# A change to a kernel

A Trainium2 kernel in raw Bass. Each change is traced through the code before it is run; then its result is given, and at the end why.

## The inputs

The reference program's inputs, by name, type and shape:

~~~text
x: float32 [3125, 256]
src: int32 [103125]
dst: int32 [103125]
edge_attr_8: float32 [103125, 8]
edge_weight: float32 [103125]
L0_gnn_Wq: float32 [256, 256]
L0_gnn_Wk: float32 [256, 256]
L0_gnn_Wv: float32 [256, 256]
L0_gnn_Wo: float32 [256, 256]
L0_ffn_router_w1: float32 [256, 128]
L0_ffn_router_b1: float32 [128]
L0_ffn_router_w2: float32 [128, 6]
L0_ffn_router_b2: float32 [6]
L0_ffn_expert_w1: float32 [6, 256, 256]
L0_ffn_expert_b1: float32 [6, 256]
L0_ffn_expert_w2: float32 [6, 256, 256]
L0_ffn_expert_b2: float32 [6, 256]
L0_ffn_expert_w3: float32 [6, 256, 256]
L0_ffn_expert_b3: float32 [6, 256]
L1_gnn_weight: float32 [256, 256]
L1_gnn_attn_l: float32 [4, 64]
L1_gnn_attn_r: float32 [4, 64]
L1_ffn_Wr: float32 [256, 8]
L1_ffn_br: float32 [8]
L1_ffn_W1: float32 [8, 256, 256]
L1_ffn_b1: float32 [8, 256]
L1_ffn_g1: float32 [8, 256]
L1_ffn_be1: float32 [8, 256]
L1_ffn_m1: float32 [8, 256]
L1_ffn_v1: float32 [8, 256]
L1_ffn_W2: float32 [8, 256, 256]
L1_ffn_b2: float32 [8, 256]
L1_ffn_g2: float32 [8, 256]
L1_ffn_be2: float32 [8, 256]
L1_ffn_m2: float32 [8, 256]
L1_ffn_v2: float32 [8, 256]
L1_ffn_Wo: float32 [8, 256, 256]
L1_ffn_bo: float32 [8, 256]
L2_gnn_W: float32 [2, 128, 256]
L2_gnn_b: float32 [2, 128]
L2_gnn_a: float32 [2, 256]
L2_ffn_weight: float32 [256, 256]
L2_ffn_bias: float32 [256]
L3_gnn_W: float32 [256, 256]
L3_gnn_b: float32 [256]
L3_ffn_gamma: float32 [256]
L3_ffn_beta: float32 [256]
L3_ffn_Wr: float32 [256, 8]
L3_ffn_br: float32 [8]
L3_ffn_W1: float32 [8, 256, 512]
L3_ffn_b1: float32 [8, 512]
L3_ffn_W2: float32 [8, 512, 256]
L3_ffn_b2: float32 [8, 256]
~~~

## The kernel

This version passes the check below. Parts that the changes do not touch are left out, as marked.

~~~python
import concourse.bass as bass
from concourse import mybir
from contextlib import ExitStack
fp32 = mybir.dt.float32
i32 = mybir.dt.int32
bf16 = mybir.dt.bfloat16
ALU = mybir.AluOpType
ACT = mybir.ActivationFunctionType
AX = mybir.AxisListType
P = 128
N = 3125
F = 256
E = 103125
TILES = -(-N // P)
NP = TILES * P
GROUP = 5
GROUPS = TILES // GROUP
# ... lines 18 to 22 left out
    def sb(self, name, shape, dt=fp32):
        return self.ctx.enter_context(self.nc.sbuf_tensor(f"{self.name}_{name}", shape, dt))
    def ps(self, name, shape, dt=fp32):
        return self.ctx.enter_context(self.nc.psum_tensor(f"{self.name}_{name}", shape, dt))
    def sem(self, name):
        self.sems.append(self.nc.alloc_semaphore(f"{self.name}_{name}"))
        return self.sems[-1]
# ... lines 30 to 32 left out
def rows(dram, g, n):
    return dram[bass.ds(g * n, n), :].rearrange("(t p) d -> p t d", p=P)
def across(vector, n):
    return vector.rearrange("(a n) -> a n", a=1).to_broadcast([P, n])
# ... lines 37 to 68 stand in the diff
        xn_ready = s.sem("xn_ready")
        turned = s.sem("turned")
# ... lines 71 to 126 stand in the diff
                    add_more(pool)
# ... lines 128 to 215 stand in the diff
    deep = w2 is not None
    KC = 2 if deep else MB
    halves = [(0, 3), (3, GROUP)]
    routed = len(router) == 4
    with ExitStack() as ctx:
        s = Scope(nc, ctx, name)
        ident = s.sb("ident", [P, P])
# ... lines 223 to 244 left out
        stats = s.sb("stats", [P, GROUP, 6])
        mv = s.sb("mv", [P, GROUP, 2])
        std = s.sb("std", [P, GROUP])
        rstd = s.sb("rstd", [P, GROUP])
        xn = s.sb("xn", [P, GROUP, F])
        xT = s.sb("xT", [P, 2, GROUP * P])
# ... lines 251 to 255 left out
        before = s.sb("before", [P, Ex, Ex])
# ... lines 257 to 272 left out
        const_loaded = s.sem("const_loaded")
# ... lines 274 to 279 left out
        var_ready = s.sem("var_ready")
        std_ready = s.sem("std_ready")
        xn_ready = s.sem("xn_ready")
        turned = s.sem("turned")
        xT_ready = s.sem("xT_ready")
# ... lines 285 to 298 left out
        stored = s.sem("stored")
# ... lines 300 to 325 left out
        for to, of in by_feature:
# ... lines 327 to 583 left out
PAIR = 2 * P
REGION = NP + PAIR
def sparse_moe_phase(nc, name, ident_dram, before_dram, x_dram, out_dram, sorted_dram, result_dram, router, gate, w1, act_1, b1,
                     w2, b2, w3, b3, inner_norm=None):
    Ex, _, H = w1.shape
    MB = H // P
# ... lines 590 to 592 left out
    BLOCKS = TILES + Ex
# ... lines 594 to 598 left out
        ident = s.sb("ident", [P, P])
# ... lines 600 to 621 left out
        xn = s.sb("xn", [P, TILES, F])
        second = s.sb("second", [P, TILES, F])
        stats = s.sb("stats", [P, GROUP, 6])
        mv = s.sb("mv", [P, GROUP, 2])
        std = s.sb("std", [P, GROUP])
        rstd = s.sb("rstd", [P, GROUP])
# ... lines 628 to 643 left out
        place = s.sb("place", [P, 2, TILES])
# ... lines 645 to 664 left out
        xs = s.sb("xs", [P, 2, F])
        xT = s.sb("xT", [P, 2, PAIR])
# ... lines 667 to 674 left out
        const_loaded = s.sem("const_loaded")
# ... lines 676 to 679 left out
        var_ready = s.sem("var_ready")
        std_ready = s.sem("std_ready")
        xn_ready = s.sem("xn_ready")
        turned = s.sem("turned")
        xT_ready = s.sem("xT_ready")
# ... lines 685 to 708 left out
        stored = s.sem("stored")
# ... lines 710 to 723 left out
        def tiles_of(g):
            return slice(g * GROUP, (g + 1) * GROUP)
# ... lines 726 to 874 left out
                def turn():
                    for a in range(2):
                        for k in range(2):
                            c = k * PAIR + a * P
                            last = nc.tensor.transpose(pX[:, c:c + P], xs[:, a, k * P:(k + 1) * P], ident[:])
                    last.then_inc(xs_turned, 1)
# ... lines 881 to 1108 left out
R = 8
SETS = 4
SLOTS = 64
MAIN = SLOTS // R
ALL_TILES = TILES + 3
COLS = -(-E // P)
N_EXTRA, EXTRA_BASE = 0, 1
NODE, START, DEGREE, TARGET = 0, 1, 2, 3
def order_phase(nc, name, a, key_dram, order_dram, keys_dram, perm, counts, natural, place, main_bodies):
    BLOCK = 13
    BLOCKS = COLS // BLOCK
    assert BLOCKS * BLOCK == COLS and BLOCKS % 2 == 0
    with ExitStack() as ctx:
        s = Scope(nc, ctx, name)
        key = s.sb("key", [P, COLS], i32)
        part = s.sb("part", [P, COLS], i32)
        low = s.sb("low", [P, COLS], bf16)
        high = s.sb("high", [P, COLS], bf16)
# ... lines 1127 to 1130 left out
        before = s.sb("before", [P, P])
# ... lines 1132 to 1145 left out
        degf = s.sb("degf", [P, TILES])
# ... lines 1147 to 1153 left out
        const_loaded = s.sem("const_loaded")
        pool_set = s.sem("pool_set")
        zero_set = s.sem("zero_set")
        hot_ready = [s.sem(f"hot_ready{u}") for u in range(2)]
# ... lines 1158 to 1170 left out
        with nc.Block() as block:
# ... lines 1172 to 1220 left out
            def _(dve):
# ... lines 1222 to 1278 left out
                dve.tensor_copy(degf[:], perm[:, 0:TILES, DEGREE]).then_inc(degf_ready, 1)
# ... lines 1280 to 1303 left out
HEADS = 8
HD = F // HEADS
MSG = HEADS * (HD + 1)
STATE = MSG + HEADS
EDGE = 1 + HEADS
BIG = 1e30
SCALE = float(HD) ** 0.5
ALL_BODIES = TILES * MAIN + 2 * SETS + SETS
def find_edges(nc, s, perm, edges_dram, edges):
    slot = s.sb("edge_slot", [P, SLOTS])
    degree = s.sb("edge_degree", [P, TILES])
    pen = s.sb("edge_pen", [P, GROUP, SLOTS])
    slot_set = s.sem("edge_slot_set")
    edges_loaded = [s.sem(f"edges_loaded{g}") for g in range(GROUPS)]
    def gather(pool):
        pool.iota(slot[:], [[1, SLOTS]], base=0, channel_multiplier=0, allow_small_or_imprecise_dtypes=True)\
            .then_inc(slot_set, 1)
# ... lines 1321 to 1343 stand in the diff
        q = s.sb("q", [P, TILES, F])
        got = [s.sb(f"got{k}", [P, R, 2 * F]) for k in range(SETS)]
        index = [s.sb(f"index{k}", [P, R], i32) for k in range(SETS)]
        prod = [s.sb(f"prod{v}", [P, R, HEADS, HD + 1]) for v in range(2)]
# ... lines 1348 to 1352 left out
        ident = s.sb("ident", [P, P])
# ... lines 1354 to 1358 left out
        turn = s.sb("turn", [P, ALL_BODIES])
# ... lines 1360 to 1366 left out
        const_loaded = s.sem("const_loaded")
# ... lines 1368 to 1381 left out
        stored = s.sem("stored")
        all_stored = s.sem("all_stored")
        bias = edges[:].bitcast(fp32).rearrange("p t s c -> p (t s) c")
        source = edges[:].rearrange("p t s c -> p (t s) c")
        def group_count(eng):
            return eng.value_load(groups[0:1, 0:1], min_val=1, max_val=TILES * MAIN // SETS)
        with nc.Block() as block:
            @block.sync
            def _(sp):
                sp.dma_start(ident[:], a["ident"]).then_inc(const_loaded, 16)
                sp.wait_ge(plan_ready, 1)
                with sp.Fori(0, group_count(sp)) as g:
                    for k in range(SETS):
# ... lines 1395 to 1397 left out
                        sp.wait_ge(stored, 16 * b + 32)
                        sp.dma_start(state_dram[bass.ds(t * P, P), :], out[k % 2][:]).then_inc(stored, 16)
                sp.wait_ge(stored, group_count(sp) * (16 * SETS) + 32)
                sp.sem_inc(all_stored, 1)
            @block.gpsimd
            def _(pool):
                pool.iota(number[:], [[1, ALL_BODIES]], base=0, channel_multiplier=0, allow_small_or_imprecise_dtypes=True)
                pool.drain().then_inc(number_set, 1)
                for k in range(SETS):
                    pool.sem_inc(released[k], 1)
                pool.sem_inc(out_ready, 1)
                pool.sem_inc(stored, 32)
                for k in range(TILES):
                    pool.indirect_dma_start(out=q[:, k, :], out_offset=None, in_=q_dram,
                                            in_offset=rows_at(perm[:, k, NODE:NODE + 1])).then_inc(q_loaded, 16)
# ... lines 1413 to 1533 left out
def overflow_phase(nc, name, perm, counts, edges_dram, kv_dram, q_dram, state_dram):
    with ExitStack() as ctx:
# ... lines 1536 to 1543 left out
        pen = s.sb("pen", [P, 1])
        one_edge = s.sb("one_edge", [P, EDGE], i32)
        row = s.sb("row", [P, 2 * F])
        prod = s.sb("prod", [P, F])
        score = s.sb("score", [P, 2, HEADS])
        top = s.sb("top", [P, HEADS])
        weight = s.sb("weight", [P, 2, HEADS])
# ... lines 1551 to 1559 left out
        stored = s.sem("stored")
# ... lines 1561 to 1570 left out
        with nc.Block() as block:
            @block.gpsimd
            def _(pool):
                def tile(t, n, base):
# ... lines 1575 to 1579 left out
                    with pool.Fori(0, n * R) as i:
# ... lines 1581 to 1587 left out
                        pool.indirect_dma_start(out=row[:], out_offset=None, in_=kv_dram,
                                                in_offset=rows_at(one_edge[:, 0:1])).then_inc(row_loaded, 16)
                    pool.wait_ge(tile_done, t + 1)
                    pool.sem_inc(pool_waited, 1)
                    pool.dma_start(state_dram[bass.ds(t * P, P), :], state[:]).then_inc(stored, 16)
                    pool.wait_ge(stored, t * 16 + 16)
# ... lines 1594 to 1604 left out
            def _(dve):
                sums = state[:, 0:MSG].rearrange("p (h d) -> p h d", h=HEADS)
# ... lines 1607 to 1609 left out
                def tile(t, n, base):
# ... lines 1611 to 1620 left out
                    with dve.Fori(0, n * R) as i:
# ... lines 1622 to 1651 left out
                        dve.tensor_tensor(sums[:, :, HD], sums[:, :, HD], weight[:, 0, :], ALU.add)
                        dve.drain()
                    dve.drain().then_inc(tile_done, 1)
                slots(dve, tile)
def own_rows(nc, s, loaded, state_dram, place, natural):
    raw = s.sb("raw", [P, TILES, STATE])
    degree = s.sb("degree", [P, TILES])
    inv = s.sb("inv", [P, GROUP, HEADS])
# ... lines 1660 to 1673 stand in the diff
                          inv[:].rearrange("p t (h a) -> p t h a", a=1).to_broadcast([P, GROUP, HEADS, HD]), ALU.mult)
        dve.drain().then_inc(ready, 1)
    return gather, normalize
CAP = 3e38
# ... lines 1678 to 1730 stand in the diff
        ident = s.sb("ident", [P, P])
        ident16 = s.sb("ident16", [P, P], bf16)
        iota = s.sb("iota", [P, P])
        picked = s.sb("picked", [P, 3, 2, SLOTS])
        low_c = s.sb("low_c", [P, P])
# ... lines 1736 to 1743 stand in the diff
        p_pair = [s.ps(f"p_pair{v}", [P, 2, 512]) for v in range(2)]
        p_turn = [s.ps(f"p_turn{v}", [P, 1024], bf16) for v in range(2)]
        p_slot = s.ps("p_slot", [P, 512])
        const_loaded = s.sem("const_loaded")
        pool_set = s.sem("pool_set")
# ... lines 1749 to 1755 stand in the diff
        row_turned = s.sem("row_turned")
        row_read = s.sem("row_read")
        row_stored = s.sem("row_stored")
        slab_stored = s.sem("slab_stored")
        def all_pairs(eng, run):
            with eng.Fori(0, PAIRS // 2) as two:
# ... lines 1762 to 1765 left out
        with nc.Block() as block:
            @block.sync
            def _(sp):
                sp.dma_start(ident[:], a["ident"]).then_inc(const_loaded, 16)
                def store(i, v):
                    sp.wait_ge(pairs_read, i * CHUNKS + (CHUNKS + 2))
                    sp.dma_start(weight_slabs[bass.ds(i * 2, 2), :, :].rearrange("t p n -> p t n"),
                                 weight_slab[v][:].rearrange("p (t h) n -> p t (h n)", t=2)).then_inc(slab_stored, 16)
                    sp.wait_ge(row_read, i * TURNS + (TURNS + 1))
                    sp.dma_start(count_rows[bass.ds(i * (2 * P), 2 * P), :].rearrange("(t p) n -> p t n", p=P),
                                 count_row[:].rearrange("p (t n) -> p t n", t=2)).then_inc(row_stored, 16)
                all_pairs(sp, store)
                sp.wait_ge(slab_stored, 16 * PAIRS + 32)
                sp.wait_ge(row_stored, 16 * PAIRS + 16)
            @block.gpsimd
# ... lines 1781 to 1787 stand in the diff
            @block.vector
            def _(dve):
                dve.wait_ge(const_loaded, 16)
                dve.wait_ge(pool_set, 1)
                dve.tensor_copy(ident16[:], ident[:])
# ... lines 1793 to 1795 left out
                def across_tiles(v, n, m):
                    return v.rearrange("p (n a) -> p n a", a=1).to_broadcast([P, n, m])
                def counting(n, m):
                    return iota[:, 0:m].rearrange("p (a m) -> p a m", a=1).to_broadcast([P, n, m])
                def pick(i):
                    dve.tensor_copy(picked[:], slots[:, :, bass.ds(i * 2, 2), :]).then_inc(slots_picked, 1)
                def build(i, v):
                    dve.wait_ge(slots_turned, i + 1)
                    pick(i + 1)
# ... lines 1805 to 1822 stand in the diff
            @block.tensor
            def _(pe):
                pe.wait_ge(ident_ready, 1)
                def turn_slots(i):
                    pe.wait_ge(slots_picked, i + 1)
                    for j in range(3):
                        last = nc.tensor.transpose(p_slot[:, j * P:(j + 1) * P],
# ... lines 1830 to 1843 stand in the diff
                        pe.wait_ge(row_read, i * TURNS + max(t, 1))
                        for b in range(t * CHUNK, min(t * CHUNK + CHUNK, BOTH)):
                            last = nc.tensor.transpose(p_turn[t % 2][:, b % CHUNK * P:(b % CHUNK + 1) * P],
# ... lines 1847 to 1850 left out
            @block.scalar
            def _(act):
# ... lines 1853 to 1859 stand in the diff
                        act.activation(weight_slab[v][:, :, at].rearrange("p n (b r) -> p n b r", b=2),
                                       of[:, BOTH:2 * BOTH], ACT.Copy).then_inc(pairs_read, 1)
                    act.wait_ge(row_stored, i * 16 + 16)
                    for t in range(TURNS):
                        act.wait_ge(row_turned, i * TURNS + (t + 1))
                        b0, b1 = t * CHUNK, min(t * CHUNK + CHUNK, BOTH)
                        act.activation(count_row[:, b0 * P:b1 * P], p_turn[t % 2][:, 0:(b1 - b0) * P], ACT.Copy)\
                            .then_inc(row_read, 1)
                act.sem_inc(pairs_read, 2)
                all_pairs(act, read)
def spill_phase(nc, name, perm, counts, src_dram, weight_dram, count_table, weight_table):
    with ExitStack() as ctx:
# ... lines 1872 to 1875 left out
        part = s.sb("part", [P, 1], i32)
# ... lines 1877 to 1881 left out
        source = s.sb("source", [P, 1], i32)
        weight = s.sb("weight", [P, 1])
# ... lines 1884 to 1888 left out
        source_loaded = s.sem("source_loaded")
        weight_loaded = s.sem("weight_loaded")
# ... lines 1891 to 1893 left out
        def rows_at(ap):
            return bass.IndirectOffsetOnAxis(ap=ap, axis=0)
        def slots(eng, body):
# ... lines 1897 to 1905 left out
        with nc.Block() as block:
            @block.gpsimd
            def _(pool):
                def tile(t, n, base):
                    with pool.Fori(0, n * R) as i:
                        at = base * R + i + 1
                        pool.wait_ge(edge_ready, at)
                        pool.sem_inc(pool_waited, 1)
                        pool.indirect_dma_start(out=source[:], out_offset=None, in_=src_dram,
                                                in_offset=rows_at(edge[:, 0:1])).then_inc(source_loaded, 16)
                        pool.indirect_dma_start(out=weight[:], out_offset=None, in_=weight_dram,
                                                in_offset=rows_at(edge[:, 0:1])).then_inc(weight_loaded, 16)
                        pool.wait_ge(cells_ready, at)
                        pool.sem_inc(pool_waited, 1)
# ... lines 1920 to 1969 left out
def edge_phase(nc, name, rows_dram, cells_of, x_dram, out_dram, numbers_dram):
    HEADS = 2
    HD = F // HEADS
    C = HD + 1
    PER = 512 // C
    PASSES = 3
    BLOCKS = -(-TILES // PASSES)
    BANKS = -(-BLOCKS * HEADS // PER)
    row = rows_dram.shape[1]
# ... lines 1979 to 1993 left out
        inv = s.sb("inv", [P, BLOCKS * HEADS])
        none = s.sb("none", [P, BLOCKS * HEADS])
        low = s.sb("low", [P, BLOCKS * HEADS * HD])
# ... lines 1997 to 2014 left out
        stored = s.sem("stored")
# ... lines 2016 to 2151 left out
        bias = s.sb("bias", [P, F])
# ... lines 2153 to 2161 left out
        stored = s.sem("stored")
# ... lines 2163 to 2200 left out
def mix_phase(nc, name, src_dram, dst_dram, table, x_dram, out_dram):
    HEADS = 4
    HD = F // HEADS
    row = table.shape[1]
    with ExitStack() as ctx:
# ... lines 2206 to 2222 left out
        stored = s.sem("stored")
        with nc.Block() as block:
# ... lines 2225 to 2250 left out
            def _(dve):
                for g in range(GROUPS):
# ... lines 2253 to 2262 left out
                    dve.tensor_tensor(score[:, t, :], score[:, t, :], by_tile(top[:, t]), ALU.subtract).then_inc(shifted, 1)
# ... lines 2264 to 2282 left out
def build_program(nc, a, out):
    def dram(name, shape, dt=fp32):
        return nc.dram_tensor(name, shape, dt, kind="Internal").ap()
    ident = a["ident"]
# ... lines 2287 to 2290 left out
    xs = [a["x"]] + [dram(f"x{i}", (NP, F)) for i in range(1, 8)]
# ... lines 2292 to 2301 left out
    with nc.sbuf_tensor("perm", [P, ALL_TILES, 4], i32) as perm, \
            nc.sbuf_tensor("counts", [1, ALL_TILES * 2], i32) as counts, \
            nc.sbuf_tensor("main_bodies", [P, TILES], fp32) as main_bodies, \
            nc.sbuf_tensor("place", [P, TILES], i32) as place, \
            nc.sbuf_tensor("natural", [P, TILES, 2], i32) as natural:
        order_phase(nc, "order", a, a["dst_key"], order, sort_keys, perm, counts, natural, place, main_bodies)
        with nc.sbuf_tensor("edges", [P, TILES, SLOTS, EDGE], i32) as edges:
            projection_phase(nc, "qkv", ident, xs[0], [a["L0_gnn_Wk"], a["L0_gnn_Wv"], a["L0_gnn_Wq"]], [kv, q],
# ... lines 2310 to 2322 stand in the diff
        ffn1(nc, a, xs[3], xs[4])
        projection_phase(nc, "h", ident, xs[4], [a["L2_gnn_W"]], [h], bias_dram=a["L2_gnn_b"],
                         dots=((a["L2_gnn_a_src"], 2), (a["L2_gnn_a_dst"], 2)))
        edge_phase(nc, "gnn2", h, count_rows, xs[4], xs[5], numbers)
        projection_phase(nc, "ffn2", ident, xs[5], [a["L2_ffn_weight"]], [xs[6]], res_dram=xs[5],
                         bias_dram=a["L2_ffn_bias"])
        projection_phase(nc, "hw", ident, xs[6], [a["L3_gnn_W"]], [hw])
        slab_phase(nc, "gnn3", hw, weight_slabs, xs[6], xs[7], a["L3_gnn_b"])
    ffn3(nc, a, xs[7], out, by_expert, by_block)
def lay_out(inputs):
    import numpy as np
    a = {k: np.asarray(v) for k, v in inputs.items()}
    def padded(v, n, value=0):
        return np.concatenate([v, np.full((n - v.shape[0],) + v.shape[1:], value, v.dtype)])
    spare = E + 2 * P
    a["x"] = padded(a["x"], NP)
    a["dst_key"] = padded(a["dst"], COLS * P, 4095)
    for k in ("src", "dst", "edge_weight"):
# ... lines 2341 to 2346 stand in the diff
    a["L1_gnn_attn_r"] = a["L1_gnn_attn_r"].reshape(F)
    a["L2_gnn_W"] = a["L2_gnn_W"].reshape(F, F).T
    a["L2_gnn_b"] = a["L2_gnn_b"].reshape(F)
# ... lines 2350 to 2368 left out
~~~

## The check

Each version is built for the chip and then run in the instruction-level simulator with its race detector on. The run must end, and the outputs must be finite and agree with the reference within bounds. A version can fail by a data race, a semaphore race, a deadlock, NaN or inf, wrong values, a read of memory that it has not written, or a refusal by the build. The simulator fills memory that was never written with NaN and refuses most reads of bytes that still belong to an earlier tile.

## Change 1, to the kernel above

~~~diff
--- before.py
+++ after.py
@@ -37,32 +37,34 @@
 def rows_at(ap):
     return bass.IndirectOffsetOnAxis(ap=ap, axis=0)
 def projection_phase(nc, name, ident_dram, a_dram, w_drams, out_drams, res_dram=None, bias_dram=None,
-                     layernorm=True, dots=(), beside=None, normalize=None):
+                     dots=(), beside=None, normalize=None):
     nout = sum(w.shape[1] for w in w_drams)
     row = sum(o.shape[1] for o in out_drams)
-    cuts = [(n, min(n + 512, nout)) for n in range(0, nout, 512)]
+    cuts = [(n, min(n + 512, row)) for n in range(0, row, 512)]
+    own_res = res_dram is not None and res_dram is not a_dram
     with ExitStack() as ctx:
         s = Scope(nc, ctx, name)
         ident = s.sb("ident", [P, P])
-        w = s.sb("w", [P, 2, nout])
-        bias = s.sb("bias", [P, nout]) if bias_dram is not None else None
+        w = s.sb("w", [P, 2, row])
+        bias = s.sb("bias", [P, row]) if bias_dram is not None else None
         dotv = [s.sb(f"dotv{i}", [P, F]) for i in range(len(dots))]
-        a = s.sb("a", [P, GROUP, F])
-        res = s.sb("res", [P, GROUP, F]) if res_dram is not None else None
+        a = s.sb("a", [P, TILES, F]) if not normalize else None
+        res = s.sb("res", [P, TILES, F]) if own_res else a
         stats = s.sb("stats", [P, GROUP, 6])
         mv = s.sb("mv", [P, GROUP, 2])
         std = s.sb("std", [P, GROUP])
         rstd = s.sb("rstd", [P, GROUP])
         epsb = s.sb("epsb", [P, 1])
-        xn = s.sb("xn", [P, GROUP, F]) if layernorm or normalize else a
-        xT = s.sb("xT", [P, GROUP, 2, P])
-        prod = s.sb("prod", [P, F])
-        og = s.sb("og", [P, GROUP, row])
+        xn = [s.sb(f"xn{v}", [P, GROUP, F]) for v in range(2)]
+        xT = [s.sb(f"xT{v}", [P, GROUP, 2, P]) for v in range(2)]
+        prod = s.sb("prod", [P, F]) if dots else None
+        og = [s.sb(f"og{v}", [P, GROUP, row]) for v in range(2)]
         tp = s.ps("tp", [P, 3 * 512])
         po = [s.ps(f"po{i}", [P, 1024]) for i in range(2)]
         const_loaded = s.sem("const_loaded")
+        folded = s.sem("folded")
         eps_set = s.sem("eps_set")
-        a_loaded = s.sem("a_loaded")
+        a_loaded = [s.sem(f"a_loaded{g}") for g in range(GROUPS)]
         res_loaded = s.sem("res_loaded")
         var_ready = s.sem("var_ready")
         std_ready = s.sem("std_ready")
@@ -71,56 +73,43 @@
         xT_ready = s.sem("xT_ready")
         product_ready = s.sem("product_ready")
         tile_out = s.sem("tile_out")
-        stored = [s.sem(f"stored{i}") for i in range(len(out_drams))]
+        stored = s.sem("stored")
         n_const = 1 + len(w_drams) + (bias is not None) + len(dots)
-        add_more, vector_more, vector_group = beside(s) if beside else (None, None, None)
+        add_more, vector_group = beside(s) if beside else (None, None)
         gather_rows, normalize_group = normalize(s, a_loaded) if normalize else (None, None)
-        def load(sp, g):
-            if not normalize:
-                sp.dma_start(a[:], rows(a_dram, g, GROUP * P)).then_inc(a_loaded, 16)
-        def load_res(sp, g):
-            if res is not None:
-                sp.dma_start(res[:], rows(res_dram, g, GROUP * P)).then_inc(res_loaded, 16)
-        def store(sp, g):
-            at = 0
-            for i, o in enumerate(out_drams):
-                sp.dma_start(rows(o, g, GROUP * P), og[:, :, at:at + o.shape[1]]).then_inc(stored[i], 16)
-                at += o.shape[1]
+        def tiles_of(g):
+            return slice(g * GROUP, (g + 1) * GROUP)
         with nc.Block() as block:
             @block.sync
             def _(sp):
+                def load(g):
+                    if not normalize:
+                        sp.dma_start(a[:, tiles_of(g), :], rows(a_dram, g, GROUP * P)).then_inc(a_loaded[g], 16)
+                load(0)
                 sp.dma_start(ident[:], ident_dram).then_inc(const_loaded, 16)
                 at = 0
                 for m in w_drams:
                     sp.dma_start(w[:, :, at:at + m.shape[1]], m.rearrange("(k p) n -> p k n", p=P))\
                         .then_inc(const_loaded, 16)
                     at += m.shape[1]
-                if bias is not None:
-                    sp.dma_start(bias[:], across(bias_dram, nout)).then_inc(const_loaded, 16)
                 for v, (vec, _) in zip(dotv, dots):
                     sp.dma_start(v[:], across(vec, F)).then_inc(const_loaded, 16)
-                load(sp, 0)
-                load_res(sp, 0)
-                with sp.Fori(0, GROUPS - 1) as g:
-                    if not normalize:
-                        sp.wait_ge(turned, g + 1)
-                    load(sp, g + 1)
-                    sp.wait_ge(tile_out, GROUP * g + GROUP + 1)
-                    load_res(sp, g + 1)
-                    store(sp, g)
-                sp.wait_ge(tile_out, GROUP * GROUPS + 1)
-                store(sp, GROUPS - 1)
-                for i in range(len(out_drams)):
-                    sp.wait_ge(stored[i], 16 * GROUPS + 16)
+                if bias is not None:
+                    sp.dma_start(bias[:, 0:nout], across(bias_dram, nout)).then_inc(const_loaded, 16)
+                for g in range(1, GROUPS):
+                    load(g)
+                if own_res:
+                    sp.dma_start(res[:], res_dram.rearrange("(t p) d -> p t d", p=P)).then_inc(res_loaded, 16)
+                for g in range(GROUPS):
+                    sp.wait_ge(tile_out, GROUP * g + GROUP)
+                    at = 0
+                    for o in out_drams:
+                        sp.dma_start(rows(o, g, GROUP * P), og[g % 2][:, :, at:at + o.shape[1]]).then_inc(stored, 16)
+                        at += o.shape[1]
+                sp.wait_ge(stored, 16 * GROUPS * len(out_drams))
             @block.gpsimd
             def _(pool):
                 pool.memset(epsb[:], EPS).then_inc(eps_set, 1)
-                for sem in (xT_ready, product_ready, tile_out):
-                    pool.sem_inc(sem, 1)
-                if normalize:
-                    pool.sem_inc(turned, 1)
-                for sem in stored:
-                    pool.sem_inc(sem, 16)
                 if gather_rows:
                     gather_rows(pool)
                 if add_more:
@@ -128,88 +117,117 @@
             @block.scalar
             def _(act):
                 act.wait_ge(eps_set, 1)
-                with act.Fori(0, GROUPS) as g:
-                    if layernorm:
+                for g in range(GROUPS):
+                    if not normalize:
                         act.wait_ge(var_ready, g + 1)
                         act.activation(std[:], mv[:, :, 1], ACT.Sqrt, bias=epsb[:, 0:1]).then_inc(std_ready, 1)
-                    act.wait_ge(turned, g + (2 if normalize else 1))
-                    act.wait_ge(product_ready, GROUP * g + 1)
-                    act.activation(xT[:].rearrange("p t k n -> p (t k n)"), tp[:, 0:2 * GROUP * P],
+                    act.wait_ge(turned, g + 1)
+                    if g >= 2:
+                        act.wait_ge(product_ready, GROUP * (g - 1))
+                    act.activation(xT[g % 2][:].rearrange("p t k n -> p (t k n)"), tp[:, 0:2 * GROUP * P],
                                    ACT.Copy).then_inc(xT_ready, 1)
             @block.tensor
             def _(pe):
-                pe.wait_ge(const_loaded, 16 * n_const)
-                with pe.Fori(0, GROUPS) as g:
-                    if layernorm or normalize:
-                        pe.wait_ge(xn_ready, g + 1)
-                    else:
-                        pe.wait_ge(a_loaded, 16 * g + 16)
-                    pe.wait_ge(xT_ready, g + 1)
+                def turn(g):
+                    pe.wait_ge(xn_ready, g + 1)
+                    if g >= 1:
+                        pe.wait_ge(xT_ready, g)
                     for t in range(GROUP):
                         for k in range(2):
                             c = (t * 2 + k) * P
-                            last = nc.tensor.transpose(tp[:, c:c + P], xn[:, t, k * P:(k + 1) * P], ident[:])
+                            last = nc.tensor.transpose(tp[:, c:c + P], xn[g % 2][:, t, k * P:(k + 1) * P], ident[:])
                     last.then_inc(turned, 1)
-                    pe.wait_ge(xT_ready, g + 2)
-                    for t in range(GROUP):
-                        pe.wait_ge(tile_out, GROUP * g + max(t, 1))
-                        for n0, n1 in cuts:
-                            for k in range(2):
-                                last = nc.tensor.matmul(po[t % 2][:, n0:n1], xT[:, t, k, :], w[:, k, n0:n1],
-                                                        start=(k == 0), stop=(k == 1))
-                        last.then_inc(product_ready, 1)
+                def product(g, t):
+                    at = g * GROUP + t
+                    if at >= 2:
+                        pe.wait_ge(tile_out, at - 1)
+                    for n0, n1 in cuts:
+                        for k in range(2):
+                            last = nc.tensor.matmul(po[at % 2][:, n0:n1], xT[g % 2][:, t, k, :], w[:, k, n0:n1],
+                                                    start=(k == 0), stop=(k == 1))
+                    last.then_inc(product_ready, 1)
+                pe.wait_ge(const_loaded, 16 * n_const)
+                turn(0)
+                if dots:
+                    pe.wait_ge(folded, 1)
+                for g in range(GROUPS):
+                    pe.wait_ge(xT_ready, g + 1)
+                    product(g, 0)
+                    product(g, 1)
+                    if g + 1 < GROUPS:
+                        turn(g + 1)
+                    for t in range(2, GROUP):
+                        product(g, t)
             @block.vector
             def _(dve):
+                def fold():
+                    at = nout
+                    for v, (_, heads) in zip(dotv, dots):
+                        for of in [w[:, k, :] for k in range(2)] + ([bias] if bias is not None else []):
+                            dve.tensor_tensor(prod[:], of[:, 0:F], v[:], ALU.mult)
+                            dve.drain()
+                            dve.tensor_reduce(of[:, at:at + heads], prod[:].rearrange("p (h d) -> p h d", h=heads),
+                                              AX.X, ALU.add)
+                            dve.drain()
+                        at += heads
+                    dve.drain().then_inc(folded, 1)
+                def measure(g):
+                    dve.wait_ge(a_loaded[g], 16)
+                    for t in range(GROUP):
+                        dve.bn_stats(stats[:, t, :], a[:, g * GROUP + t, :])
+                    dve.drain()
+                    for t in range(GROUP):
+                        last = dve.bn_aggr(mv[:, t, :], stats[:, t, :])
+                    last.then_inc(var_ready, 1)
+                def scale(g):
+                    if g >= 2:
+                        dve.wait_ge(turned, g - 1)
+                    if normalize:
+                        normalize_group(dve, g, xn[g % 2], xn_ready)
+                        return
+                    dve.wait_ge(std_ready, g + 1)
+                    dve.reciprocal(rstd[:], std[:])
+                    dve.drain()
+                    for t in range(GROUP):
+                        last = dve.tensor_scalar(xn[g % 2][:, t, :], a[:, g * GROUP + t, :], mv[:, t, 0:1], rstd[:, t:t + 1],
+                                                 ALU.subtract, ALU.mult)
+                    last.then_inc(xn_ready, 1)
+                def take(g, t):
+                    at = g * GROUP + t
+                    dve.wait_ge(product_ready, at + 1)
+                    if t == 0 and g >= 2:
+                        dve.wait_ge(stored, 16 * len(out_drams) * (g - 1))
+                    src, to = po[at % 2][:, 0:row], og[g % 2][:, t, :]
+                    if bias is None and res is not None and res_dram is not None:
+                        dve.tensor_tensor(to, src, res[:, at, :], ALU.add).then_inc(tile_out, 1)
+                    elif bias is None:
+                        dve.tensor_copy(to, src).then_inc(tile_out, 1)
+                    elif res_dram is not None:
+                        dve.tensor_tensor(to, src, bias[:], ALU.add)
+                        dve.drain()
+                        dve.tensor_tensor(to, to, res[:, at, :], ALU.add).then_inc(tile_out, 1)
+                    else:
+                        dve.tensor_tensor(to, src, bias[:], ALU.add).then_inc(tile_out, 1)
+                if not normalize:
+                    measure(0)
+                    scale(0)
+                else:
+                    scale(0)
                 dve.wait_ge(const_loaded, 16 * n_const)
-                with dve.Fori(0, GROUPS) as g:
-                    if layernorm:
-                        dve.wait_ge(a_loaded, 16 * g + 16)
-                        for t in range(GROUP):
-                            dve.bn_stats(stats[:, t, :], a[:, t, :])
-                        dve.drain()
-                        for t in range(GROUP):
-                            last = dve.bn_aggr(mv[:, t, :], stats[:, t, :])
-                        last.then_inc(var_ready, 1)
-                        dve.wait_ge(std_ready, g + 1)
-                        dve.reciprocal(rstd[:], std[:])
-                        dve.drain()
-                        for t in range(GROUP):
-                            last = dve.tensor_scalar(xn[:, t, :], a[:, t, :], mv[:, t, 0:1], rstd[:, t:t + 1],
-                                                     ALU.subtract, ALU.mult)
-                        last.then_inc(xn_ready, 1)
-                    if normalize:
-                        dve.wait_ge(turned, g + 1)
-                        normalize_group(dve, g, xn, xn_ready)
-                    if res is not None:
-                        dve.wait_ge(res_loaded, 16 * g + 16)
-                    for i in range(len(out_drams)):
-                        dve.wait_ge(stored[i], 16 * g + 16)
-                    for t in range(GROUP):
-                        dve.wait_ge(product_ready, GROUP * g + t + 2)
-                        src = po[t % 2][:, 0:nout]
-                        out = og[:, t, 0:nout]
-                        if bias is not None:
-                            dve.tensor_tensor(out, src, bias[:], ALU.add)
-                            if res is not None:
-                                dve.drain()
-                                dve.tensor_tensor(out, out, res[:, t, :], ALU.add)
-                        elif res is not None:
-                            dve.tensor_tensor(out, src, res[:, t, :], ALU.add)
-                        else:
-                            dve.tensor_copy(out, src)
-                        at = nout
-                        for v, (_, heads) in zip(dotv, dots):
-                            dve.drain()
-                            dve.tensor_tensor(prod[:], out, v[:], ALU.mult)
-                            dve.drain()
-                            dve.tensor_reduce(og[:, t, at:at + heads],
-                                              prod[:].rearrange("p (h d) -> p h d", h=heads), AX.X, ALU.add)
-                            at += heads
-                        dve.drain().then_inc(tile_out, 1)
+                if dots:
+                    fold()
+                if own_res:
+                    dve.wait_ge(res_loaded, 16)
+                for g in range(GROUPS):
+                    if g + 1 < GROUPS and not normalize:
+                        measure(g + 1)
+                    take(g, 0)
+                    if g + 1 < GROUPS:
+                        scale(g + 1)
+                    for t in range(1, GROUP):
+                        take(g, t)
                     if vector_group:
                         vector_group(dve, g)
-                if vector_more:
-                    vector_more(dve)
 def moe_phase(nc, name, ident_dram, x_dram, out_dram, router, gate, w1, hidden_act, w2, w3, b3, inner_norm=None):
     Ex, _, H = w1.shape
     MB = H // P
@@ -1321,23 +1339,23 @@
         for k in range(TILES):
             pool.indirect_dma_start(out=edges[:, k].rearrange("p s c -> p (s c)"), out_offset=None, in_=edges_dram,
                                     in_offset=rows_at(perm[:, k, START:START + 1])).then_inc(edges_loaded[k // GROUP], 16)
-    def compute(dve):
-        dve.tensor_copy(degree[:], perm[:, 0:TILES, DEGREE])
-        dve.wait_ge(slot_set, 1)
+    def compute(dve, g):
+        if g == 0:
+            dve.tensor_copy(degree[:], perm[:, 0:TILES, DEGREE])
+            dve.wait_ge(slot_set, 1)
+            dve.drain()
+        mine = slice(g * GROUP, (g + 1) * GROUP)
+        dve.tensor_tensor(pen[:], slot[:].rearrange("p (a s) -> p a s", a=1).to_broadcast([P, GROUP, SLOTS]),
+                          degree[:, mine].rearrange("p (t a) -> p t a", a=1).to_broadcast([P, GROUP, SLOTS]), ALU.is_ge)
         dve.drain()
-        for g in range(GROUPS):
-            mine = slice(g * GROUP, (g + 1) * GROUP)
-            dve.tensor_tensor(pen[:], slot[:].rearrange("p (a s) -> p a s", a=1).to_broadcast([P, GROUP, SLOTS]),
-                              degree[:, mine].rearrange("p (t a) -> p t a", a=1).to_broadcast([P, GROUP, SLOTS]), ALU.is_ge)
-            dve.drain()
-            dve.tensor_scalar(pen[:], pen[:], -BIG, None, ALU.mult)
-            dve.drain()
-            dve.wait_ge(edges_loaded[g], 16 * GROUP)
-            bias = edges[:].bitcast(fp32)[:, mine, :, 1:EDGE]
-            dve.tensor_tensor(bias, bias, pen[:].rearrange("p t (s a) -> p t s a", a=1).to_broadcast([P, GROUP, SLOTS, HEADS]),
-                              ALU.add)
-            dve.drain()
-    return gather, compute, None
+        dve.tensor_scalar(pen[:], pen[:], -BIG, None, ALU.mult)
+        dve.drain()
+        dve.wait_ge(edges_loaded[g], 16 * GROUP)
+        bias = edges[:].bitcast(fp32)[:, mine, :, 1:EDGE]
+        dve.tensor_tensor(bias, bias, pen[:].rearrange("p t (s a) -> p t s a", a=1).to_broadcast([P, GROUP, SLOTS, HEADS]),
+                          ALU.add)
+        dve.drain()
+    return gather, compute
 def attention_phase(nc, name, a, perm, main_bodies, edges, kv_dram, q_dram, state_dram):
     with ExitStack() as ctx:
         s = Scope(nc, ctx, name)
@@ -1660,14 +1678,15 @@
     def gather(pool):
         for k in range(TILES):
             pool.indirect_dma_start(out=raw[:, k, :], out_offset=None, in_=state_dram[0:NP, :],
-                                    in_offset=rows_at(place[:, k:k + 1])).then_inc(loaded, 16)
+                                    in_offset=rows_at(place[:, k:k + 1])).then_inc(loaded[k // GROUP], 16)
     def normalize(dve, g, to, ready):
-        dve.tensor_scalar(degree[:], natural[:, :, 1], 0.0, None, ALU.is_gt)
-        dve.wait_ge(loaded, 16 * TILES)
-        sums = raw[:, bass.ds(g * GROUP, GROUP), 0:MSG].rearrange("p t (h d) -> p t h d", h=HEADS)
+        if g == 0:
+            dve.tensor_scalar(degree[:], natural[:, :, 1], 0.0, None, ALU.is_gt)
+        dve.wait_ge(loaded[g], 16 * GROUP)
+        sums = raw[:, g * GROUP:(g + 1) * GROUP, 0:MSG].rearrange("p t (h d) -> p t h d", h=HEADS)
         dve.reciprocal(inv[:], sums[:, :, :, HD])
         dve.drain()
-        dve.tensor_tensor(inv[:], inv[:], degree[:, bass.ds(g * GROUP, GROUP)].rearrange("p (t a) -> p t a", a=1)
+        dve.tensor_tensor(inv[:], inv[:], degree[:, g * GROUP:(g + 1) * GROUP].rearrange("p (t a) -> p t a", a=1)
                           .to_broadcast([P, GROUP, HEADS]), ALU.mult)
         dve.drain()
         dve.tensor_tensor(to[:].rearrange("p t (h d) -> p t h d", h=HEADS), sums[:, :, :, 0:HD],
@@ -1678,53 +1697,53 @@
 TABLE_TILES = TILES + 1
 SLOT_TILES = TABLE_TILES + 2
 NOWHERE = 999.0
-def find_slots(nc, s, natural, src_dram, weight_dram, slots):
+def find_slots(nc, s, natural, links_dram, slots):
     low, high, weight = slots[:, 0], slots[:, 1], slots[:, 2]
     slot = s.sb("slot", [P, SLOTS])
     degf = s.sb("degf", [P, TILES])
-    source = s.sb("source", [P, TILES, SLOTS], i32)
+    link = s.sb("link", [P, TILES, SLOTS, 2], i32)
     part = s.sb("part", [P, TILES, SLOTS], i32)
     valid = s.sb("valid", [P, TILES, SLOTS])
     slot_set = s.sem("slot_set")
-    source_loaded = s.sem("source_loaded")
-    weight_loaded = s.sem("weight_loaded")
+    link_loaded = s.sem("link_loaded")
     real = slice(0, TILES)
     def gather(pool):
         pool.iota(slot[:], [[1, SLOTS]], base=0, channel_multiplier=0, allow_small_or_imprecise_dtypes=True)\
             .then_inc(slot_set, 1)
-        for to, of, sem in ((source, src_dram, source_loaded), (weight, weight_dram, weight_loaded)):
-            for k in range(TILES):
-                pool.indirect_dma_start(out=to[:, k, :], out_offset=None, in_=of,
-                                        in_offset=bass.IndirectOffsetOnAxis(ap=natural[:, k, 0:1], axis=0))\
-                    .then_inc(sem, 16)
-    def compute(dve):
-        dve.tensor_copy(degf[:], natural[:, :, 1])
-        dve.memset(low[:, TILES:SLOT_TILES, :], NOWHERE)
-        dve.memset(high[:, TILES:SLOT_TILES, :], 0.0)
-        dve.memset(weight[:, TILES:SLOT_TILES, :], 0.0)
-        dve.drain()
-        dve.wait_ge(slot_set, 1)
-        dve.tensor_tensor(valid[:], slot[:].rearrange("p (a s) -> p a s", a=1).to_broadcast([P, TILES, SLOTS]),
-                          degf[:].rearrange("p (t a) -> p t a", a=1).to_broadcast([P, TILES, SLOTS]), ALU.is_lt)
-        dve.wait_ge(source_loaded, 16 * TILES)
-        dve.tensor_scalar(part[:], source[:], P - 1, None, ALU.bitwise_and)
-        dve.drain()
-        dve.tensor_copy(low[:, real, :], part[:])
-        dve.drain()
-        dve.tensor_scalar(part[:], source[:], 7, None, ALU.logical_shift_right)
-        dve.scalar_tensor_tensor(low[:, real, :], low[:, real, :], -NOWHERE, valid[:], ALU.add, ALU.mult)
-        dve.drain()
-        dve.tensor_copy(high[:, real, :], part[:])
-        dve.tensor_scalar(low[:, real, :], low[:, real, :], NOWHERE, None, ALU.add)
-        dve.wait_ge(weight_loaded, 16 * TILES)
-        dve.drain()
-    return gather, compute, None
+        for k in range(TILES):
+            pool.indirect_dma_start(out=link[:, k].rearrange("p s c -> p (s c)"), out_offset=None, in_=links_dram,
+                                    in_offset=rows_at(natural[:, k, 0:1])).then_inc(link_loaded, 16)
+    def compute(dve, g):
+        if g == 0:
+            dve.tensor_copy(degf[:], natural[:, :, 1])
+            dve.memset(low[:, TILES:SLOT_TILES, :], NOWHERE)
+            dve.memset(high[:, TILES:SLOT_TILES, :], 0.0)
+            dve.memset(weight[:, TILES:SLOT_TILES, :], 0.0)
+            dve.drain()
+            dve.wait_ge(slot_set, 1)
+            dve.tensor_tensor(valid[:], slot[:].rearrange("p (a s) -> p a s", a=1).to_broadcast([P, TILES, SLOTS]),
+                              degf[:].rearrange("p (t a) -> p t a", a=1).to_broadcast([P, TILES, SLOTS]), ALU.is_lt)
+        if g == GROUPS - 2:
+            dve.wait_ge(link_loaded, 16 * TILES)
+            dve.tensor_scalar(part[:], link[:, :, :, 0], P - 1, None, ALU.bitwise_and)
+            dve.drain()
+            dve.tensor_copy(low[:, real, :], part[:])
+            dve.drain()
+            dve.tensor_scalar(part[:], link[:, :, :, 0], 7, None, ALU.logical_shift_right)
+            dve.scalar_tensor_tensor(low[:, real, :], low[:, real, :], -NOWHERE, valid[:], ALU.add, ALU.mult)
+            dve.drain()
+            dve.tensor_copy(high[:, real, :], part[:])
+            dve.tensor_scalar(low[:, real, :], low[:, real, :], NOWHERE, None, ALU.add)
+            dve.tensor_copy(weight[:, real, :], link[:].bitcast(fp32)[:, :, :, 1])
+            dve.drain()
+    return gather, compute
 def table_phase(nc, name, a, slots, count_rows, weight_slabs):
     CHUNK = 8
     CHUNKS = P // CHUNK
     PAIRS = TABLE_TILES // 2
     BOTH = 2 * TILES
     HALF = CHUNK // 2
+    AHEAD = 4
     TURNS = -(-BOTH // CHUNK)
     with ExitStack() as ctx:
         s = Scope(nc, ctx, name)
@@ -1736,8 +1755,8 @@
         second = s.sb("second", [P, 1])
         high_c = s.sb("high_c", [P, P])
         w_c = s.sb("w_c", [P, P])
-        hot = [s.sb(f"hot{v}", [P, CHUNK, P]) for v in range(2)]
-        spread = s.sb("spread", [P, P, 2 * BOTH])
+        hot = [s.sb(f"hot{b}", [P, CHUNK, P]) for b in range(AHEAD)]
+        spread = [s.sb(f"spread{b}", [P, CHUNK, 2 * BOTH]) for b in range(AHEAD)]
         count_slab = s.sb("count_slab", [P, BOTH, P], bf16)
         count_row = s.sb("count_row", [P, BOTH * P])
         weight_slab = [s.sb(f"weight_slab{v}", [P, BOTH, P]) for v in range(2)]
@@ -1749,7 +1768,7 @@
         ident_ready = s.sem("ident_ready")
         slots_picked = s.sem("slots_picked")
         slots_turned = s.sem("slots_turned")
-        spread_ready = s.sem("spread_ready")
+        slots_read = s.sem("slots_read")
         hot_ready = s.sem("hot_ready")
         pairs_summed = s.sem("pairs_summed")
         pairs_read = s.sem("pairs_read")
@@ -1781,7 +1800,7 @@
             def _(pool):
                 pool.iota(iota[:], [[1, P]], base=0, channel_multiplier=0, allow_small_or_imprecise_dtypes=True)
                 pool.drain().then_inc(pool_set, 1)
-                pool.sem_inc(pairs_summed, 2)
+                pool.sem_inc(pairs_summed, AHEAD)
                 pool.sem_inc(row_read, 1)
                 pool.sem_inc(row_stored, 16)
                 pool.sem_inc(slab_stored, 32)
@@ -1805,18 +1824,17 @@
                     dve.tensor_copy(low_c[:], p_slot[:, 0:P])
                     dve.tensor_scalar(high_c[:], p_slot[:, P:2 * P], second[:, 0:1], None, ALU.add)
                     dve.tensor_copy(w_c[:], p_slot[:, 2 * P:3 * P])
-                    dve.drain()
-                    dve.wait_ge(pairs_summed, i * CHUNKS + 2)
-                    dve.tensor_tensor(spread[:, :, 0:BOTH], across_tiles(high_c[:], P, BOTH), counting(P, BOTH),
-                                      ALU.is_equal)
-                    dve.drain()
-                    dve.tensor_tensor(spread[:, :, BOTH:2 * BOTH], spread[:, :, 0:BOTH], across_tiles(w_c[:], P, BOTH),
-                                      ALU.mult)
-                    dve.drain().then_inc(spread_ready, 1)
+                    dve.drain().then_inc(slots_read, 1)
                     for c in range(CHUNKS):
+                        at = slice(c * CHUNK, (c + 1) * CHUNK)
+                        to = spread[c % AHEAD]
                         dve.wait_ge(pairs_summed, i * CHUNKS + (c + 1))
-                        dve.tensor_tensor(hot[c % 2][:], across_tiles(low_c[:, c * CHUNK:(c + 1) * CHUNK], CHUNK, P),
-                                          counting(CHUNK, P), ALU.is_equal).then_inc(hot_ready, 1)
+                        dve.tensor_tensor(to[:, :, 0:BOTH], across_tiles(high_c[:, at], CHUNK, BOTH), counting(CHUNK, BOTH),
+                                          ALU.is_equal)
+                        dve.tensor_tensor(hot[c % AHEAD][:], across_tiles(low_c[:, at], CHUNK, P), counting(CHUNK, P), ALU.is_equal)
+                        dve.drain()
+                        dve.tensor_tensor(to[:, :, BOTH:2 * BOTH], to[:, :, 0:BOTH], across_tiles(w_c[:, at], CHUNK, BOTH),
+                                          ALU.mult).then_inc(hot_ready, 1)
                     dve.drain()
                 pick(0)
                 all_pairs(dve, build)
@@ -1830,14 +1848,14 @@
                                                    picked[:, j].rearrange("p t s -> p (t s)"), ident[:])
                     last.then_inc(slots_turned, 1)
                 def sum_pairs(i, v):
-                    pe.wait_ge(spread_ready, i + 1)
+                    pe.wait_ge(slots_read, i + 1)
                     turn_slots(i + 1)
                     for c in range(CHUNKS):
                         pe.wait_ge(hot_ready, i * CHUNKS + (c + 1))
                         pe.wait_ge(pairs_read, i * CHUNKS + (c + 1))
                         for r in range(CHUNK):
                             at = p_pair[c % 2][:, r // HALF, r % HALF * 2 * BOTH:(r % HALF + 1) * 2 * BOTH]
-                            last = nc.tensor.matmul(at, hot[c % 2][:, r, :], spread[:, c * CHUNK + r, :], start=True, stop=True)
+                            last = nc.tensor.matmul(at, hot[c % AHEAD][:, r, :], spread[c % AHEAD][:, r, :], start=True, stop=True)
                         last.then_inc(pairs_summed, 1)
                     pe.wait_ge(pairs_read, i * CHUNKS + (CHUNKS + 2))
                     for t in range(TURNS):
@@ -1853,7 +1871,7 @@
                 def read(i, v):
                     act.wait_ge(slab_stored, i * 16 + 16)
                     for c in range(CHUNKS):
-                        act.wait_ge(pairs_summed, i * CHUNKS + (c + 3))
+                        act.wait_ge(pairs_summed, i * CHUNKS + (c + (AHEAD + 1)))
                         at = slice(c * CHUNK, (c + 1) * CHUNK)
                         of = p_pair[c % 2][:, :, 0:HALF * 2 * BOTH].rearrange("p b (r n) -> p n b r", r=HALF)
                         act.activation(count_slab[:, :, at].rearrange("p n (b r) -> p n b r", b=2), of[:, 0:BOTH], ACT.Copy)
@@ -2310,13 +2328,13 @@
                              beside=lambda s: find_edges(nc, s, perm, a["edges"], edges))
             attention_phase(nc, "gnn0", a, perm, main_bodies, edges, kv, q, state)
         overflow_phase(nc, "over", perm, counts, a["edges"], kv, q, state)
-        projection_phase(nc, "wo", ident, None, [a["L0_gnn_Wo"]], [xs[1]], res_dram=xs[0], layernorm=False,
+        projection_phase(nc, "wo", ident, None, [a["L0_gnn_Wo"]], [xs[1]], res_dram=xs[0],
                          normalize=lambda s, loaded: own_rows(nc, s, loaded, state, place, natural))
         ffn0(nc, a, xs[1], xs[2], by_expert, by_block)
         with nc.sbuf_tensor("slots", [P, 3, SLOT_TILES, SLOTS], fp32) as slots:
             projection_phase(nc, "xt", ident, xs[2], [a["L1_gnn_weight"]], [xt],
                              dots=((a["L1_gnn_attn_l"], 4), (a["L1_gnn_attn_r"], 4)),
-                             beside=lambda s: find_slots(nc, s, natural, a["src"], a["edge_weight"], slots))
+                             beside=lambda s: find_slots(nc, s, natural, a["links"], slots))
             table_phase(nc, "tables", a, slots, count_rows, weight_slabs)
         spill_phase(nc, "spill", perm, counts, a["src"], a["edge_weight"], count_table, weight_table)
         mix_phase(nc, "gnn1", a["src"], a["dst"], xt, xs[2], xs[3])
@@ -2341,6 +2359,7 @@
         a[k] = padded(a[k].reshape(E, 1), spare)
     attributes = np.ascontiguousarray(a.pop("edge_attr_8"))
     a["edges"] = np.concatenate([a["src"], padded(attributes.view(np.int32), spare)], axis=1)
+    a["links"] = np.concatenate([a["src"], a["edge_weight"].view(np.int32)], axis=1)
     for k in ("q", "k", "v", "o"):
         a[f"L0_gnn_W{k}"] = a[f"L0_gnn_W{k}"].T
     a["L1_gnn_attn_l"] = a["L1_gnn_attn_l"].reshape(F)
~~~

### Trace

1. Hunks in diff order.
   - `projection_phase` head: drops `layernorm`. `w` and `bias` widen to `row`, `a` and `res` hold all 25 tiles, `xn`/`xT`/`og` become pairs. `folded` is added, `a_loaded` becomes a list of 5, `stored` becomes one semaphore.
   - Sync block: loads all groups ahead and stores from `og[g % 2]`.
   - Pool block: drops the initial credits.
   - Scalar, tensor and vector blocks: unrolled. They gain `turn`, `product`, `fold`, `measure`, `scale`, `take`.
   - `find_edges.compute` takes `g`.
   - `own_rows` uses `loaded[k // GROUP]`.
   - `find_slots` gathers `link` pairs from `links`.
   - `table_phase`: `hot` and `spread` become rings of 4, `slots_read` replaces `spread_ready`, credits become `AHEAD`.
   - `build_program` and `lay_out`: call sites and `a["links"]`.

2. Widths. qkv has `nout` = `row` = 768, so `cuts` are (0,512) and (512,768), each inside one bank of `po`. For "h" and "xt" the extra columns are the dots. The old code wrote only `nout` plus the heads into `og` and stored `row` columns, so `row` equals that sum: 260 and 264. `fold` writes `of[:, at:at + heads]` from `nout` up, so every column of `w` that `w[:, k, n0:n1]` reads is loaded or folded. Banks: `tp` 3, two `po` of 2 each, 7 of 8.

3. Is `fold` the same arithmetic? Row p of `w[:, k, :]` is one input feature, and summing `w*v` over each head's columns gives a matrix whose product with x is the old dot. For "h" the old dot included the bias, and `[bias]` is folded too. `prod` is rewritten only after a drain. The product waits `folded`, so PE never meets half-written columns. `dve.wait_ge(const_loaded, 16 * n_const)` precedes `fold()`. Values agree up to rounding.

4. Residual choice. "ffn2" has `res_dram` identical to `a_dram`, so `res = a`, whose groups were waited for in `measure`. "wo" has `a` None and owns `res`, covered by `dve.wait_ge(res_loaded, 16)`. "qkv", "hw", "xt" and "h" get `res = a`, but `take` also tests `res_dram`, so nothing is added. All four branches give the old sums.

5. `stats`, `mv`, `std`. `measure(1)` writes `mv` after `scale(0)`, which waited `std_ready` 1, so ACT has read group 0. ACT writes `std` for group 1 after `var_ready` 2, which follows `reciprocal` of group 0 on the in-order vector queue. Drains separate `bn_stats` from `bn_aggr` and `reciprocal` from its use.

6. `xn`, `tp`, `xT`. `scale(2)` waits `turned` 1: turn 0 has finished with `xn[0]`. `turn(1)` waits `xT_ready` 1: ACT has emptied `tp`. ACT at g=2 waits `product_ready` 5: all five products of group 0 have read `xT[0]`; at g=4 it waits 15, groups 0 to 2. `product(0,2)` waits `tile_out` 1, so tile 0 has left `po[0]`; the last, at=24, waits 23, so tile 22 is out. Across groups at=5 uses `po[1]` and waits 4, tile 3 taken. Each count matches its buffer's previous user.

7. Deadlock? In trip g the vector queue does `measure(g+1)`, `take(g,0)`, `scale(g+1)`, `take(g,1..4)`. PE does products 0 and 1, `turn(g+1)`, then products 2 to 4. `product(g,1)` needs `tile_out` 5g, all from groups up to g-1. `turn(g+1)` needs `xn_ready` g+2, set after only `take(g,0)`. `scale(g+1)` needs ACT's square root for g+1, after ACT copied group g, whose turn preceded `product(g,0)`. ACT's `product_ready` need at g+1 is 5g, already met. `take(g,2)` needs `product(g,2)`, behind `turn(g+1)`, whose input is ready. At g=4 no turn or scale remains. The chain moves, and sync issues every load before waiting on `tile_out`.

8. Does `take(2,0)` overwrite `og[0]` under its store? It waits `stored` 32 for qkv, 16 otherwise, which is the full total of group 0. Sync may already have issued group 1, since `tile_out` reached 10, so up to 64 can arrive on the same semaphore. The Trainium skill's DMA page says two DMAs in flight on one semaphore can fill a count before the first has landed, and that completion is not FIFO per issuing engine. Strictly, some of those 32 could come from group 1. Group 0 was issued about five tiles earlier. No line makes sync wait for group 0 before issuing group 1, so this stays open as a possible B or C.

9. How likely is it to show? The kept `slab_stored` has the same shape: a credit of 32, ACT waits `i * 16 + 16`, and sync issues slab i-1 without waiting for slab i-2. Its later row stores use another semaphore. So the checked build already contains a wait for the older of two sync-queue stores; that is evidence about the detector, not proof of order. The gap here is about one group, ten 384-to-512-column fp32 matmul pairs for qkv and fewer elsewhere, against a 2 MB store.

10. `a_loaded[g]` has one DMA per group, or five gathers waited at the full 80 through `loaded[g]`. `own_rows` computes `degree` at g=0, with a drain before its first read. Its writes to `inv` follow in-order reads with drains between.

11. `find_edges.compute(dve, g)` runs for all five g through `vector_group`. `degree` is drained, `edges_loaded[g]` is waited at 80, and both beside-functions return two values, matching `add_more, vector_group`.

12. `find_slots`. `links` is (E+256, 2), and `rows_at(natural[:, k, 0:1])` scales by a row of 2, so 128 words give 64 interleaved pairs. Column 0 is `src`, column 1 the weight bits; `link[:].bitcast(fp32)[:, :, :, 1]` recovers the weights. The work runs at `g == GROUPS - 2`, i.e. g=3, which occurs, after `link_loaded` 400. `valid` was written at g=0, many drains earlier. `part` is copied to `low` and drained before the shift rewrites it. Tiles 25 to 27 keep their memsets. Invalid weights stay unmasked as designed, since `low` is NOWHERE there. A larger `link` adds 12,800 bytes; the phase is near 110 KB, and qkv with `edges` near 142 KB.

13. Table rings. Pool credits `pairs_summed` with 4. DVE at chunk n waits n+1, so n-3 real sums, including chunk n-4, the former user of slot c%4; 16 chunks divide by 4, so the ring holds across slabs. ACT waits n+5, i.e. n+1 real. PE waits `pairs_read` n+1 with credit 2: chunk n-2 read, matching `c % 2`. Changing the credit and ACT's constant together keeps them consistent.

14. `slots_read` follows the drain after the three `p_slot` copies, and PE waits it before `turn_slots(i + 1)`, so `p_slot` is not overwritten early. `hot_ready` rides the final multiply, with both compares drained first. Shapes [P,8,50] and [P,8,128] match; a matmul writes 100 columns, four per bank = 400. The last `pick` reads tiles 26 and 27, which are memset.

15. Weighing. Every count traced equals its buffer's need, and no unwritten column, cycle or illegal operand appears. The riskiest new access is `og[g % 2]` rewritten in `take`, covered by `dve.wait_ge(stored, 16 * len(out_drams) * (g - 1))`. That is the right total but shared by two groups' stores. The forecast is a pass, with a semaphore race there as the main alternative.

Verdict before the run: it passes the check (chance of passing: 69 in 100).

### Result

The version failed with a semaphore race.

~~~text
SemaphoreRace: DVE (I-822) waits for semaphore $116 qkv_stored >= 32, which can be met by SP (I-397) (incremented it to 16), SP (I-398) (incremented it to 32) and also by SP (I-400) (incremented it to 48), SP (I-401) (incremented it to 64): on hardware the wait may pass after either.
~~~

## Trying a fix

Step 8 already found this: `take(2, 0)` is DVE I-822 waiting for `qkv_stored` 32, meant for SP I-397 and I-398 (group 0), while I-400 and I-401 (group 1) may fill it. Each half of `og` needs its own semaphore.

~~~diff
--- before.py
+++ after.py
@@ -74,5 +74,5 @@
         product_ready = s.sem("product_ready")
         tile_out = s.sem("tile_out")
-        stored = s.sem("stored")
+        stored = [s.sem(f"stored{v}") for v in range(2)]
         n_const = 1 + len(w_drams) + (bias is not None) + len(dots)
         add_more, vector_group = beside(s) if beside else (None, None)
@@ -105,7 +105,8 @@
                     at = 0
                     for o in out_drams:
-                        sp.dma_start(rows(o, g, GROUP * P), og[g % 2][:, :, at:at + o.shape[1]]).then_inc(stored, 16)
+                        sp.dma_start(rows(o, g, GROUP * P), og[g % 2][:, :, at:at + o.shape[1]]).then_inc(stored[g % 2], 16)
                         at += o.shape[1]
-                sp.wait_ge(stored, 16 * GROUPS * len(out_drams))
+                for v in range(2):
+                    sp.wait_ge(stored[v], 16 * len(out_drams) * ((GROUPS + 1 - v) // 2))
             @block.gpsimd
             def _(pool):
@@ -197,5 +198,5 @@
                     dve.wait_ge(product_ready, at + 1)
                     if t == 0 and g >= 2:
-                        dve.wait_ge(stored, 16 * len(out_drams) * (g - 1))
+                        dve.wait_ge(stored[g % 2], 16 * len(out_drams) * (g // 2))
                     src, to = po[at % 2][:, 0:row], og[g % 2][:, t, :]
                     if bias is None and res is not None and res_dram is not None:
~~~

Before `take(g, 0)` only groups g-2 and older of its parity have been issued, and the wait counts all of them; group g's own stores follow through `tile_out`. Counts for qkv are 32, 32 and 64 at g = 2, 3 and 4, and the closing waits ask 96 and 64. The cost is one semaphore per phase. A second fault hidden later, most likely in the table rings or the new gathers, is the main risk. Chance of passing: 83 in 100.

The patched version passed the check.

The run confirms that the race on `qkv_stored` is gone and that no further fault stops the check; the patched version was not run on a chip. The patch cures the fault, and stores of two groups may still overlap. "Each half of `og` needs its own semaphore" is too strong: sync could instead wait for group g-1's stores before issuing group g's, giving up that overlap.

## Why change 1 failed

The Trainium skill's DMA page decides the case: with two DMAs in flight on one semaphore, the later one's early completions can fill the count, so each in-flight slot takes its own. A chip could be harmed: `og[0]` may be rewritten while a lagging engine still reads it. Before the change, `stored[i]` was waited at `16 * g + 16` before group g was written, so one store was in flight per semaphore.

The trace in hindsight. Step 8 reached the cause ("No line makes sync wait for group 0 before issuing group 1"), yet left it open. Step 9 then set it aside by a time gap and the `slab_stored` resemblance. A gap orders nothing.

The resemblance leaves out a wait. Before `read(2)` waits for slab store 0, `read(1)` has passed `act.wait_ge(row_stored, i * 16 + 16)`, so row store 0, issued by sync after slab store 0, has completed. Within one ring a later packet's write comes after an earlier packet's read, so where both stores use the same rings, slab store 0 has read its half of `weight_slab` by then. "Its later row stores use another semaphore" dismissed that line. In the failing version `og` has no such second wait; the patched version separates the counts instead.

Step 15's "covered by" was therefore false. Two smaller slips: the qkv cuts in step 9 are 512 and 256 columns, and in step 12 `link` occupies 12,800 bytes per partition but replaces 6,400 of `source`, so growth is 6,400.

To carry over. When a single buffer becomes a pair, or DMAs on one semaphore can otherwise overlap, check whether the next DMA can be issued before the wait for the older one has passed. If both increment one semaphore and the wait counts only the older, a correct total does not show which has landed, unless the next DMA is issued only after the older one's full count, or another wait already shows that the older one is done.
